# A change to a kernel

A Trainium2 kernel in raw Bass. Each change is traced through the code before it is run; then its result is given, and at the end why.

## The inputs

From the reference program:

~~~python
kernel_name = 'mk_decoder_postln_d1_seqx_r2_4d4750'
~~~

The reference program's inputs, by name, type and shape:

~~~text
x: float32 [16, 256, 512]
ctx_1024: float32 [16, 256, 512]
mask_BxSxS2_ik1: int32 [16, 256, 256]
L0_attn_Wq: float32 [1024, 512]
L0_attn_bq: float32 [1024]
L0_attn_Wk: float32 [1024, 512]
L0_attn_bk: float32 [1024]
L0_attn_Wv: float32 [1024, 512]
L0_attn_bv: float32 [1024]
L0_attn_Wo: float32 [512, 1024]
L0_attn_bo: float32 [512]
L0_xattn_Wv: float32 [512, 64]
L0_xattn_Wk: float32 [512, 64]
L0_xattn_Wq: float32 [512, 64]
L0_xattn_Wo: float32 [64, 512]
L0_xattn_bo: float32 [512]
L0_ffn_gate_weight: float32 [32, 512]
L0_ffn_gate_up_proj: float32 [32, 768, 512]
L0_ffn_down_proj: float32 [32, 512, 384]
~~~

## The kernel

This version passes the check below. Parts that the changes do not touch are left out, as marked.

~~~python
import concourse.bass as bass
from concourse import mybir
from contextlib import ExitStack
import math
F32 = mybir.dt.float32
F16 = mybir.dt.float16
I32 = mybir.dt.int32
ALU = mybir.AluOpType
ACT = mybir.ActivationFunctionType
AX = mybir.AxisListType
P = 128
B, S, D = 16, 256, 512
N = B * S
H, DK = 16, 64
E = H * DK
DC = D // P
EC = E // P
TT = S // P
NX, TOP, CAP, F = 32, 8, 512, 384
FC = F // P
CC = CAP // P
XD = 64
WGU = DC * 2 * F
WDN = FC * D
EPS = 1e-5
LOG_P_SCALE = math.log(4096.0)
SCORE = 1.0 / 8.0
W_SCALE = 256.0
P_SCALE = 4096.0
HV = DK + 1
PT = 4
PARTS = ((0, 0), (0, 1), (1, 0))
LOW, HIGH = 32, CAP // 32
QUARTERS = P // LOW
ROUND = 1.5 * 2 ** 28
HALF_CODE = N // 2
def count(b, per, c=0):
    return b * per + c
def past(eng, sem, value):
    if isinstance(value, int) and value <= 0:
        return
    eng.wait_ge(sem, value)
def wait_apart(eng, sem, value, held, times):
    if not isinstance(value, int):
        value = eng.snap(eng.to_reg(value))
    eng.wait_ge(held, times)
    past(eng, sem, value)
def waits_apart(eng, held, times, *waits):
    waits = [(sem, value if isinstance(value, int) else eng.snap(eng.to_reg(value))) for sem, value in waits]
    for sem, value in waits:
        eng.wait_ge(held, times)
        past(eng, sem, value)
def build(nc, xT, x_rows, ctxT, mask, wqT, wkT, wvT, woT, bq, bk, bv, bo,
          x_wv, x_wk, x_wq, x_wo, x_bo, gateT, wguT, wdnT, out):
    ctx = ExitStack()
    with ctx:
        def sb(name, shape, dt=F32):
            return ctx.enter_context(nc.sbuf_tensor(name, shape, dt))
        def sem(name):
            return ctx.enter_context(nc.semaphore(name))
        x2_rows = nc.dram_tensor("x2_rows", [N, D + NX], F32, kind="Internal").ap()
        acc_rows = nc.dram_tensor("acc_rows", [N + CAP, D], F32, kind="Internal").ap()
        XQ, XK, XV = slice(0, XD), slice(XD, 3 * XD), slice(3 * XD, 4 * XD)
        XG = slice(4 * XD, 4 * XD + NX)
        arena_wo = sb("arena_wo", [P, 3 * 2 * DC * E + 2 * EC * D], F16)
        arena_w = arena_wo[:, 0:3 * 2 * DC * E]
        arena_o = arena_wo[:, 3 * 2 * DC * E:]
        wqkv = arena_w[:, :].rearrange("p (w s c n) -> p w s c n", w=3, s=2, c=DC)
        wo = arena_o[:, :].rearrange("p (s c n) -> p s c n", s=2, c=EC)
        wx = sb("wx", [P, 2, DC, 4 * XD + NX], F16)
        wxo = sb("wxo", [P, 2, D], F16)
# ... lines 72 to 75 left out
        ident = sb("ident", [P, P])
        before = sb("before", [P, P], F16)
        ones = sb("ones", [P, P], F16)
        count_i = sb("count_i", [P, LOW + HIGH + TT], I32)
        token = sb("token", [P, TT])
        code = sb("code", [P, TT])
        low_no = sb("low_no", [P, LOW], F16)
        high_no = sb("high_no", [P, HIGH], F16)
# ... lines 84 to 106 left out
        xr, z, x1, x2 = (arena_r[:, k] for k in range(4))
        x2_parts = x1[:, :, :].rearrange("p t n -> p (t n)").bitcast(F16).rearrange("p (t s n) -> p t s n", t=TT, s=2)
        before_f32 = z[:, 0, 0:P]
        stats1 = sb("stats1", [P, TT, 6])
        mv1 = sb("mv1", [P, TT, 2])
        ve1 = sb("ve1", [P, TT])
        rstd1 = sb("rstd1", [P, TT])
        stats2 = sb("stats2", [P, TT, 6])
        mv2 = sb("mv2", [P, TT, 2])
        ve2 = sb("ve2", [P, TT])
# ... lines 117 to 121 left out
        x1T = sb("x1T", [P, 2, DC, S], F16)
        q2 = sb("q2", [P, 2, S], F16)
        k2 = sb("k2", [P, 2, S], F16)
        v2 = sb("v2", [P, 2, TT, XD], F16)
        p2 = sb("p2", [P, TT, S])
# ... lines 127 to 129 left out
        rden2 = sb("rden2", [P, TT])
        p2T = sb("p2T", [P, 2, 2, S], F16)
        o2 = sb("o2", [P, 2, S], F16)
        x2T = stage[:, 1, 1024:2048].bitcast(F16).rearrange("p (t m n) -> p t m n", t=TT, m=2 * DC)
        top_l = sb("top_l", [P, TT, 8])
        neg_l = sb("neg_l", [P, TT])
        ex = sb("ex", [P, TT, NX])
# ... lines 137 to 141 left out
        sel = sb("sel", [P, TT, NX], F16)
        sel_sum = sb("sel_sum", [P, 2, NX], F16)
# ... lines 144 to 146 left out
        place32 = sb("place32", [P, TT * NX])
        low_neg = sb("low_neg", [P, TT * NX], F16)
        high_one = sb("high_one", [P, TT * NX], F16)
        hots = stage[:, 1, 2048:4096].bitcast(F16)
        hot_low = hots[:, 0:TT * NX * LOW].rearrange("p (n a) -> p n a", a=LOW)
        hot_high = hots[:, TT * NX * LOW:TT * NX * (LOW + HIGH)].rearrange("p (n a) -> p n a", a=HIGH)
        slots = sb("slots", [P, NX, HIGH])
# ... lines 154 to 166 left out
                                         .rearrange("p (g t) -> p g t", g=GROUPS) for k in range(8, 12))
        NW = WGU + WDN
# ... lines 169 to 174 stand in the diff
        xg_parts = arena_p[:, :].bitcast(F16).rearrange("p (b c n) -> p b c n", b=2, c=CC)[:, :, :, 0:2 * D]
        xgT = [a[:, 0:2 * DC * CAP].rearrange("p (m n) -> p m n", m=2 * DC) for a in (arena_v, arena_x)]
# ... lines 177 to 179 left out
        bank = [ctx.enter_context(nc.psum_tensor(f"bank{i}", [P, 512], F32)) for i in range(8)]
        ps_qk = bank[0]
        ps_v = bank[1]
        ps_s = (bank[2:4], bank[4:6])
        ps_o = bank[6][:, 0:4 * HV].rearrange("p (g d) -> p g d", g=4)
        ps_x = bank[7]
        ps_gate = bank[7][:, 0:TT * NX].rearrange("p (t e) -> p t e", t=TT)
        ps_pos = bank[7][:, 0:TT * NX]
# ... lines 188 to 198 stand in the diff
        ld_w = [sem("ld_w0"), sem("ld_w1")]
        ld_setup = [sem(f"ld_setup{k}") for k in range(6)]
# ... lines 201 to 205 left out
        qk_mm, qk_hi, qk_lo = sem("qk_mm"), sem("qk_hi"), sem("qk_lo")
        s_mm, s_maxd, s_negd = sem("s_mm"), sem("s_maxd"), sem("s_negd")
        e_done, p_hi, p_lo = sem("e_done"), sem("p_hi"), sem("p_lo")
        p_turned = [sem(f"p_turned{k}") for k in range(PT)]
        v_mm, v_hi, v_lo = sem("v_mm"), sem("v_hi"), sem("v_lo")
        pv_mm, o_rden, o_done = sem("pv_mm"), sem("o_rden"), sem("o_done")
        o_hi, o_lo, o_turned = sem("o_hi"), sem("o_lo"), sem("o_turned")
        bv_hi, bv_lo, bv_mm, bo_done = sem("bv_hi"), sem("bv_lo"), sem("bv_mm"), sem("bo_done")
        wo_mm, xb_done = sem("wo_mm"), sem("xb_done")
        ln1, ln1_rstd, x1_done, x1b_done = sem("ln1"), sem("ln1_rstd"), sem("x1_done"), sem("x1b_done")
        x1t_mm, x1t_hi, x1t_lo = sem("x1t_mm"), sem("x1t_hi"), sem("x1t_lo")
        ct_hi, ct_lo = sem("ct_hi"), sem("ct_lo")
        kv_mm, kv_hi, kv_lo = sem("kv_mm"), sem("kv_hi"), sem("kv_lo")
        q2_mm, q2_hi, q2_lo = sem("q2_mm"), sem("q2_hi"), sem("q2_lo")
        s2_mm, mask_done, s2_dve = sem("s2_mm"), sem("mask_done"), sem("s2_dve")
        e2_done, r2_done, p2_done = sem("e2_done"), sem("r2_done"), sem("p2_done")
        t2_mm, t2_hi, t2_lo = sem("t2_mm"), sem("t2_hi"), sem("t2_lo")
        pv2_mm, o2_hi, o2_lo = sem("pv2_mm"), sem("o2_hi"), sem("o2_lo")
        out2_mm = sem("out2_mm")
        ln2, ln2_rstd, x2_done = sem("ln2"), sem("ln2_rstd"), sem("x2_done")
# ... lines 226 to 231 stand in the diff
        table = sem("table")
        from_done, cur_done = sem("from_done"), sem("cur_done")
# ... lines 234 to 236 left out
        ew_hi, ew_lo_gu, ew_lo_dn = sem("ew_hi"), sem("ew_lo_gu"), sem("ew_lo_dn")
# ... lines 238 to 249 left out
        N_CONST, N_CONSTV = 12, 7
        Q0, K0, V0, Q1, K1, V1, Q2, K2, O0, O1, X3, XO = range(12)
        SETUP = 12
        EH, EQ = E // 2, E // 4
        PIECES = {Q0: (0, 0, EQ), Q1: (0, EQ, EQ), Q2: (0, EH, EH), K0: (1, 0, EQ), K1: (1, EQ, EQ), K2: (1, EH, EH),
# ... lines 255 to 283 left out
        def rounds_apart(ramp, work, drain):
            ramp()
# ... lines 286 to 292 stand in the diff
            return ap[bass.ds(b * S, S), :].rearrange("(t p) n -> p t n", p=P)
        block = ctx.enter_context(nc.Block())
        @block.sync
        def _(sp):
# ... lines 297 to 299 left out
            def columns(n):
                w, at, width = PIECES[n]
# ... lines 302 to 332 left out
            def load_expert(e, place):
                sp.dma_start(stage[:, place, 0:WGU].rearrange("p (c f) -> p c f", c=DC),
                             wguT[e].rearrange("(c p) f -> p c f", p=P)).then_inc(ld_w[place], 16)
                sp.dma_start(stage[:, place, WGU:NW].rearrange("p (c n) -> p c n", c=FC),
                             wdnT[e].rearrange("(c p) n -> p c n", p=P)).then_inc(ld_w[place], 16)
# ... lines 338 to 375 left out
            def turn_x2(u):
                past(sp, gate_mm, u)
                sp.wait_ge(parts_hi, count(u, 1, 1))
                sp.wait_ge(parts_lo, count(u, 1, 1))
                for k in range(TT):
                    sp.dma_start_transpose(x2T[:, k], x2_parts[:, k].rearrange("p s n -> p (s n)")).then_inc(x2_turned, 16)
            def store_parts(u):
                sp.wait_ge(parts_lo, count(u, 1, 1))
                sp.dma_start(rows_of(x2_rows[:, 0:D], u), x1[:, :, :]).then_inc(st_parts, 16)
            def load_first():
                sp.wait_ge(pv_mm, B * EC)
# ... lines 387 to 395 stand in the diff
                turn_probs(0, 1)
# ... lines 397 to 480 left out
            def drain():
# ... lines 482 to 491 left out
                turn_x2(B - 2)
# ... lines 493 to 499 stand in the diff
                store_weights(B - 1)
            rounds_apart(ramp, work, drain)
            def turn_tokens(e, k, landed):
                used = count(e, FC, -FC)
# ... lines 504 to 511 left out
            def turn_first():
# ... lines 513 to 519 stand in the diff
            def next_but_one(e, place):
                sp.wait_ge(ew_lo_gu, count(e, 1, 1))
                sp.wait_ge(ew_lo_dn, count(e, 1, 1))
                load_expert(e + 2, place)
# ... lines 524 to 544 left out
        def _(pe):
            def split_mm(out_ap, lhs, rhs, chunks):
                for n, (a, c) in enumerate(PARTS):
                    for i in range(chunks):
                        mm = pe.matmul(out_ap, lhs(a, i), rhs(c, i),
                                       start=(n == 0 and i == 0), stop=(n == 2 and i == chunks - 1))
                return mm
            def half_mm(bank, lhs, rhs, chunks):
                per = chunks // 2
                for n, (a, c) in enumerate(PARTS):
                    for i in range(per):
                        for h in range(2):
                            mm = pe.matmul(bank[h * XD:(h + 1) * XD, 0:S], lhs(a, h * per + i), rhs(c, h * per + i),
                                           start=(n == 0 and i == 0), stop=(n == 2 and i == per - 1),
                                           skip_group_check=True)
                return mm
# ... lines 561 to 615 left out
            def project(b, t, head):
                if t == 0:
                    pe.wait_ge(o_turned, count(b, EC // 2 * 16, EC // 2 * 16))
                    if head:
                        pe.wait_ge(v_lo, count(b + 1, 4, 4))
                    else:
                        pe.wait_ge(x1t_lo, count(b - 1, TT, 1))
                else:
                    pe.wait_ge(ln1, count(b, 7, t))
                split_mm(ps_v[:, :], lambda a, i: oT[:, i // 2, 4 * (i % 2) + 2 * a + t, :],
# ... lines 626 to 639 stand in the diff
                pe.wait_ge(ln1, count(b, 7, TT))
                if isinstance(b, int) and b == 0:
                    pe.wait_ge(w_split_lo, SETUP)
                split_mm(ps_v[:, 0:S], lambda a, i: wx[:, a, i, XK],
                         lambda c, i: ct[:, c, i, :], DC)
                for t in range(TT):
                    mm = split_mm(ps_v[:, S + t * XD:S + (t + 1) * XD],
                                  lambda a, i: ct[:, a, i, t * P:(t + 1) * P], lambda c, i: wx[:, c, i, XV], DC)
# ... lines 648 to 697 stand in the diff
                pe.wait_ge(rt, count(b, RT, CODED))
                if route:
                    pe.wait_ge(ln2, count(b + 1, 7, TT))
                for e in range(NX):
                    for t in range(TT):
# ... lines 703 to 708 stand in the diff
                              start=True, stop=True).then_inc(warm, 1)
            def free_scores():
                pe.wait_ge(e_done, 2 * B * EC)
# ... lines 712 to 891 left out
            def drain():
# ... lines 893 to 906 left out
                keep_warm(WARM_ROUTE[0])
                cross_weigh(B - 2)
# ... lines 909 to 935 stand in the diff
            pe.wait_ge(warm, WARM_START)
            rounds(pe, ramp, work, drain)
            def up_gate(e, k, turned):
                pe.wait_ge(xg_turned[k], turned)
                pe.wait_ge(ew_lo_gu, count(e, 1, 1))
# ... lines 941 to 981 left out
        def _(act):
# ... lines 983 to 1020 left out
            def values_hi(b, g):
# ... lines 1022 to 1025 left out
                nc.scalar.activation(v[:, 0, t, half * H // 2:(half + 1) * H // 2, 0:DK],
                                     ps_v[:, :].rearrange("p (h d) -> p h d", d=DK), ACT.Copy,
                                     scale=1.0 / W_SCALE).then_inc(v_hi, 1)
            def split_bv():
                act.wait_ge(ld_bias, 48)
                nc.scalar.activation(bv_parts[:, 0, :], bqkv[:, 2, :], ACT.Copy, scale=W_SCALE).then_inc(bv_hi, 1)
            def x1_hi(b, t):
# ... lines 1033 to 1039 stand in the diff
                nc.scalar.activation(ct[:, 0, :, :], ct32[:, :, :], ACT.Copy).then_inc(ct_hi, 1)
            def kv2_hi(b):
                act.wait_ge(kv_mm, count(b, 1, 1))
                past(act, pv2_mm, count(b, 1))
                nc.scalar.activation(k2[:, 0, :], ps_v[:, 0:S], ACT.Copy, scale=1.0 / W_SCALE).then_inc(kv_hi, 1)
                nc.scalar.activation(v2[:, 0].rearrange("p t n -> p (t n)"), ps_v[:, S:S + TT * XD], ACT.Copy,
                                     scale=1.0 / W_SCALE).then_inc(kv_hi, 1)
# ... lines 1047 to 1053 stand in the diff
                    ins = nc.scalar.activation(p2[:, t, :], p2[:, t, :], ACT.Exp, bias=n2[:, t:t + 1],
                                               accum_out=den2[:, t:t + 1])
                ins.then_inc(e2_done, 1)
# ... lines 1057 to 1068 stand in the diff
            def weights_hi(e, k, part, place, loads):
                if part == GU:
# ... lines 1071 to 1083 stand in the diff
                act.wait_ge(qk_mm, B * EC)
                act.wait_ge(v_mm, B * 4)
# ... lines 1086 to 1268 left out
            def drain():
# ... lines 1270 to 1282 left out
                o2_high(B - 2)
                parts_high(B - 2)
# ... lines 1285 to 1299 stand in the diff
            def expert(e, k, ahead, loads):
                if ahead:
                    weights_hi(e + 1, 1 - k, GU, k, loads)
                for f in range(FC):
# ... lines 1304 to 1330 left out
        def _(dve):
            vec = nc.vector
            def low(dst, src, hi, scale=1.0):
                return vec.scalar_tensor_tensor(out=dst, in0=src, scalar=scale, in1=hi, op0=ALU.mult, op1=ALU.subtract)
# ... lines 1335 to 1381 left out
            def residual1(b, t):
                dve.wait_ge(wo_mm, count(b, TT, t + 1))
                if t == 0:
                    dve.wait_ge(xb_done, count(b, 1, 1))
                    past(dve, x1b_done, count(b, 1))
                    past(dve, ln2, count(b, 7))
                vec.scalar_tensor_tensor(out=z[:, t, :], in0=ps_v[:, :], scalar=1.0 / W_SCALE, in1=xr[:, t, :],
                                         op0=ALU.mult, op1=ALU.add).then_inc(ln1, 1)
            def moments(b, rows, stats, mv, ve, ln, before_it):
                for t in range(TT):
                    dve.wait_ge(ln, count(b, 7, t + 1))
                    vec.bn_stats(stats[:, t, :], rows[:, t, :]).then_inc(ln, 1)
                for t in range(TT):
                    wait_apart(dve, ln, count(b, 7, TT + t + 1), s_constv, N_CONSTV)
                    vec.bn_aggr(mv[:, t, :], stats[:, t, :]).then_inc(ln, 1)
                past(dve, before_it, count(b, 1))
                dve.wait_ge(ln, count(b, 7, 6))
                vec.tensor_scalar(ve[:, :], mv[:, :, 1], EPS, None, ALU.add).then_inc(ln, 1)
            def norm1(b):
                for t in range(TT):
                    if t == 0:
                        dve.wait_ge(ln1_rstd, count(b, 1, 1))
                        past(dve, st_parts, count(b, 16))
                        past(dve, x2_turned, count(b, TT * 16))
                    vec.scalar_tensor_tensor(out=x1[:, t, :], in0=z[:, t, :], scalar=mv1[:, t, 0:1],
                                             in1=rstd1[:, t:t + 1].to_broadcast([P, D]),
# ... lines 1408 to 1414 stand in the diff
                low(ct[:, 1, :, :], ct32[:, :, :], ct[:, 0, :, :]).then_inc(ct_lo, 1)
            def kv2_lo(b):
                dve.wait_ge(kv_hi, count(b, 2, 2))
                low(k2[:, 1, :], ps_v[:, 0:S], k2[:, 0, :], 1.0 / W_SCALE).then_inc(kv_lo, 1)
                low(v2[:, 1].rearrange("p t n -> p (t n)"), ps_v[:, S:S + TT * XD],
# ... lines 1420 to 1431 stand in the diff
                dve.wait_ge(s2_dve, count(b, 3, 2))
                vec.tensor_scalar(n2[:, :], m2[:, :], -1.0, None, ALU.mult).then_inc(s2_dve, 1)
# ... lines 1434 to 1451 stand in the diff
                    if t == 0:
                        dve.wait_ge(ln2_rstd, count(b, 1, 1))
                        past(dve, st_x2, count(b, 16))
                        past(dve, parts_lo, count(b, 1))
                    vec.tensor_scalar(x2[:, t, :], x1[:, t, :], mv2[:, t, 0:1], rstd2[:, t:t + 1],
                                      ALU.subtract, ALU.mult).then_inc(x2_done, 1)
            def step(b, n):
                past(dve, rt, count(b, RT, n))
            def parts_low(b):
                dve.wait_ge(parts_hi, count(b, 1, 1))
                vec.tensor_tensor(x2_parts[:, :, 1, :], x2[:, :, :], x2_parts[:, :, 0, :], ALU.subtract).then_inc(parts_lo, 1)
# ... lines 1463 to 1469 stand in the diff
                by_row = lambda ap: ap.unsqueeze(2).to_broadcast([P, TT, NX])
                dve.wait_ge(rt_exp, count(b, 1, 1))
                vec.reciprocal(rden_l[:, :], den_l[:, :]).then_inc(rt, 1)
                step(b, 4)
                vec.tensor_tensor(pr[:, :, :], ex[:, :, :], by_row(rden_l[:, :]), ALU.mult).then_inc(rt, 1)
# ... lines 1475 to 1485 left out
            def share(b):
# ... lines 1487 to 1489 left out
                vec.reciprocal(w_rsum[:, :], w_sum[:, :]).then_inc(rt, 1)
                step(b, 13)
                past(dve, st_w, count(b, 16))
                vec.scalar_tensor_tensor(out=w32[:, :, :], in0=pr[:, :, :], scalar=1.0 / W_SCALE, in1=by_row(w_rsum[:, :]),
# ... lines 1494 to 1505 stand in the diff
            def tell_low(b):
                step(b, 18)
                past(dve, slot_mm, count(b, 1))
                vec.tensor_tensor(hot_low[:, :, :], low_no[:, :].unsqueeze(1).to_broadcast([P, TT * NX, LOW]),
                                  low_neg[:, :].unsqueeze(2).to_broadcast([P, TT * NX, LOW]), ALU.is_equal).then_inc(rt, 1)
            def tell_high(b):
                vec.tensor_tensor(hot_high[:, :, :], high_no[:, :].unsqueeze(1).to_broadcast([P, TT * NX, HIGH]),
                                  high_one[:, :].unsqueeze(2).to_broadcast([P, TT * NX, HIGH]), ALU.is_equal).then_inc(rt, 1)
                vec.tensor_scalar(code[:, :], token[:, :], float(HALF_CODE), -2.0 * HALF_CODE - 1.0, ALU.is_gt, ALU.mult)\
                   .then_inc(rt, 1)
                step(b, 21)
                vec.tensor_tensor(code[:, :], code[:, :], token[:, :], ALU.add).then_inc(rt, 1)
                step(b, 22)
                for t in range(TT):
                    at = slice(t * NX, (t + 1) * NX)
                    vec.tensor_scalar(hot_high[:, at, :], hot_high[:, at, :], code[:, t:t + 1], None, ALU.mult).then_inc(rt, 1)
                vec.tensor_scalar(token[:, :], token[:, :], float(TT * P), None, ALU.add).then_inc(rt, 1)
            def add_slots(b):
                dve.wait_ge(slot_mm, count(b, 1, 1))
                if isinstance(b, int) and b == 0:
# ... lines 1526 to 1531 stand in the diff
                dve.wait_ge(slot_done, B)
                for q in range(QUARTERS):
                    vec.tensor_copy(slot_code[q * LOW:(q + 1) * LOW, at, :],
# ... lines 1535 to 1547 left out
                vec.tensor_copy(idx_from[:, at, :], tok0[:, at, :]).then_inc(table, 1)
                vec.tensor_tensor(idx_to[:, at, :], tok0[:, at, :], tok[:, at, :], ALU.add).then_inc(table, 1)
            def weights_lo(e, k, part, place, n, done):
                dve.wait_ge(ew_hi, count(e, 2, n))
# ... lines 1552 to 1557 stand in the diff
                weights_lo(e, k, slice(WGU, NW), place, 2, ew_lo_dn)
# ... lines 1559 to 1740 left out
            def drain():
# ... lines 1742 to 1754 left out
                q2_low(B - 2)
                heads_out(B - 1, 5)
                masked(B - 2)
# ... lines 1758 to 1811 stand in the diff
                if ahead:
                    gate_up_lo(e + 1, 1 - k, k)
                for f in range(FC):
# ... lines 1815 to 1847 left out
        def _(pool):
# ... lines 1849 to 1902 left out
            def normalise2(b):
                pool.wait_ge(r2_done, count(b, 1, 1))
                gp.tensor_tensor(p2[:, :, :], p2[:, :, :], rden2[:, :].unsqueeze(2).to_broadcast([P, TT, S]), ALU.mult)\
                  .then_inc(p2_done, 1)
# ... lines 1907 to 2029 left out
            def drain():
# ... lines 2031 to 2039 left out
                mask_rows(B - 1)
# ... lines 2041 to 2047 stand in the diff
            def column(dst, k, src, e, done):
# ... lines 2049 to 2114 left out
    rows = lambda m: a(m).reshape(N, -1)
# ... lines 2116 to 2131 left out
~~~

## The check

Each version is built for the chip and then run in the instruction-level simulator with its race detector on. The run must end, and the outputs must be finite and agree with the reference within bounds. A version can fail by a data race, a semaphore race, a deadlock, NaN or inf, wrong values, a read of memory that it has not written, or a refusal by the build. The simulator fills memory that was never written with NaN and refuses most reads of bytes that still belong to an earlier tile.

## Change 1, to the kernel above

~~~diff
--- before.py
+++ after.py
@@ -169,6 +169,8 @@
         ew = arena_w[:, 0:4 * NW].rearrange("p (b s n) -> p b s n", b=2, s=2)
         ew_gu = ew[:, :, :, 0:WGU].rearrange("p b s (c f) -> p b s c f", c=DC)
         ew_dn = ew[:, :, :, WGU:NW].rearrange("p b s (c n) -> p b s c n", c=FC)
+        second_gu = arena_o[:, 0:2 * WGU].bitcast(F32)
+        second_dn = arena_w[:, 4 * NW + 2 * FC * CAP:4 * NW + 2 * FC * CAP + 2 * WDN].bitcast(F32)
         hT = arena_w[:, 4 * NW:4 * NW + 2 * FC * CAP].rearrange("p (s f n) -> p s f n", s=2, f=FC)
         y = arena_o[:, :].bitcast(F32).rearrange("p (b c n) -> p b c n", b=2, c=CC)
         xg = arena_p[:, :].rearrange("p (b c n) -> p b c n", b=2, c=CC)
@@ -188,11 +190,15 @@
         ps_slot = bank[7][0:LOW, :].rearrange("p (e h) -> p e h", e=NX)
         ps_h = (bank[0:2], bank[2:4])
         ps_y = bank[4:8]
+        ps_x1_last, ps_x2_last = (bank[4], bank[5]), (bank[2], bank[4])
+        ps_x_last = bank[6]
+        ps_gate_last = ps_x_last[:, 0:TT * NX].rearrange("p (t e) -> p t e", t=TT)
+        ps_slot_last = bank[0][0:LOW, :].rearrange("p (e h) -> p e h", e=NX)
         FIRST = (slice(0, 2), slice(2, NX))
         ps_warm = bank[3]
         WARM_START = 16
-        WARM_ROUTE = (10, 12, 16)
-        WARM = (16, 16)
+        WARM_ROUTE = (10, 12)
+        WARM = (10, 14)
         WARM_FIRST = 24
         s_const = sem("s_const")
         s_constv = sem("s_constv")
@@ -226,6 +232,8 @@
         st_x2 = sem("st_x2")
         parts_hi, parts_lo, st_parts, x2_turned = sem("parts_hi"), sem("parts_lo"), sem("st_parts"), sem("x2_turned")
         gate_mm, rt_exp, rt = sem("gate_mm"), sem("rt_exp"), sem("rt")
+        x2t_mm, x2t_hi, x2t_lo = sem("x2t_mm"), sem("x2t_hi"), sem("x2t_lo")
+        told, slot_last = sem("told"), sem("slot_last")
         pos_mm, slot_mm, slot_done = sem("pos_mm"), sem("slot_mm"), sem("slot_done")
         st_w = sem("st_w")
         warm = sem("warm")
@@ -286,7 +294,14 @@
             for r in range(4, B):
                 work(r)
             drain()
-        x1_bank = (ps_v, ps_x)
+        def last(b):
+            return isinstance(b, int) and b == B - 1
+        def x1_bank(b, t):
+            return (ps_x1_last if last(b) else (ps_v, ps_x))[t]
+        def cross_bank(b):
+            return ps_x_last if last(b) else ps_x
+        def gate_bank(b):
+            return ps_gate_last if last(b) else ps_gate
         def cols(r):
             return bass.ds(r * S, S)
         def rows_of(ap, b):
@@ -387,9 +402,12 @@
                 sp.wait_ge(o_turned, B * EC // 2 * 16)
                 load_expert(0, 0)
             def load_second():
-                sp.wait_ge(ew_lo_gu, 1)
-                sp.wait_ge(ew_lo_dn, 1)
-                load_expert(1, 0)
+                sp.wait_ge(wo_mm, B * TT)
+                sp.wait_ge(ew_hi, 1)
+                sp.dma_start(second_gu.rearrange("p (c f) -> p c f", c=DC),
+                             wguT[1].rearrange("(c p) f -> p c f", p=P)).then_inc(ld_w[0], 16)
+                sp.dma_start(second_dn.rearrange("p (c n) -> p c n", c=FC),
+                             wdnT[1].rearrange("(c p) n -> p c n", p=P)).then_inc(ld_w[0], 16)
             def ramp():
                 turn_probs(0, 0)
                 cross_pieces()
@@ -493,7 +511,6 @@
                 store_parts(B - 2)
                 store_x2(B - 2)
                 load_second()
-                turn_x2(B - 1)
                 store_weights(B - 2)
                 store_x2(B - 1)
                 store_parts(B - 1)
@@ -513,7 +530,8 @@
                 for c in range(CC):
                     sp.wait_ge(ld_first[c], 16)
                     sp.dma_start_transpose(xgT[0][:, :, c * P:(c + 1) * P], xg_parts[:, 0, c, :]).then_inc(xg_turned[0], 16)
-            sp.wait_ge(slot_mm, B)
+            sp.wait_ge(slot_mm, B - 1)
+            sp.wait_ge(slot_last, 1)
             turn_first()
             load_expert(2, 1)
             turn_tokens(1, 1, 64)
@@ -626,14 +644,16 @@
                          lambda c, i: wo[:, c, i, :], EC).then_inc(wo_mm, 1)
             def turn_x1(b, t, fill):
                 pe.wait_ge(x1_done, count(b, TT, t + 1))
-                if t == 0:
+                if last(b):
+                    pe.wait_ge(e_done, 2 * B * EC)
+                elif t == 0:
                     pe.wait_ge(kv_lo, count(b, 2, 2))
                 elif fill:
                     pe.wait_ge(rt_exp, count(b - 1, 1, 1))
                 else:
                     pe.wait_ge(bo_done, 1)
                 for c in range(DC):
-                    mm = pe.transpose(x1_bank[t][:, c * P:(c + 1) * P], x1[:, t, c * P:(c + 1) * P], ident[:, :])
+                    mm = pe.transpose(x1_bank(b, t)[:, c * P:(c + 1) * P], x1[:, t, c * P:(c + 1) * P], ident[:, :])
                 mm.then_inc(x1t_mm, 1)
             def ctx_kv(b):
                 pe.wait_ge(ct_lo, count(b, 1, 1))
@@ -648,50 +668,64 @@
                 mm.then_inc(kv_mm, 1)
             def cross_q(b, fill):
                 pe.wait_ge(x1t_lo, count(b, TT, TT))
-                if fill:
+                if last(b):
+                    pe.wait_ge(o_done, B * EC)
+                elif fill:
                     pe.wait_ge(rt, count(b - 1, RT, POS_READ))
-                half_mm(ps_x, lambda a, i: wx[:, a, i, XQ], lambda c, i: x1T[:, c, i, :], DC).then_inc(q2_mm, 1)
+                half_mm(cross_bank(b), lambda a, i: wx[:, a, i, XQ], lambda c, i: x1T[:, c, i, :], DC).then_inc(q2_mm, 1)
             def cross_scores(b):
                 pe.wait_ge(q2_lo, count(b, 1, 1))
                 pe.wait_ge(kv_lo, count(b, 2, 1))
                 pe.wait_ge(s_const, N_CONST)
                 for t in range(TT):
-                    mm = split_mm(ps_x[:, t * S:(t + 1) * S], lambda a, i: q2[:, a, t * P:(t + 1) * P],
+                    mm = split_mm(cross_bank(b)[:, t * S:(t + 1) * S], lambda a, i: q2[:, a, t * P:(t + 1) * P],
                                   lambda c, i: k2[:, c, :], 1)
                 mm.then_inc(s2_mm, 1)
             def cross_turn(b):
                 pe.wait_ge(p2_done, count(b, 1, 1))
                 for c in range(2):
                     for t in range(TT):
-                        mm = pe.transpose(ps_x[:, c * S + t * P:c * S + (t + 1) * P],
+                        mm = pe.transpose(cross_bank(b)[:, c * S + t * P:c * S + (t + 1) * P],
                                           p2[:, t, c * P:(c + 1) * P], ident[:, :])
                 mm.then_inc(t2_mm, 1)
             def cross_weigh(b):
                 pe.wait_ge(t2_lo, count(b, 1, 1))
-                half_mm(ps_x, lambda a, i: v2[:, a, i, :], lambda c, i: p2T[:, c, i, :], 2).then_inc(pv2_mm, 1)
+                half_mm(cross_bank(b), lambda a, i: v2[:, a, i, :], lambda c, i: p2T[:, c, i, :], 2).then_inc(pv2_mm, 1)
             def cross_project(b, t):
                 if t == 0:
                     pe.wait_ge(o2_lo, count(b, 1, 1))
                 else:
                     pe.wait_ge(ln2, count(b, 7, t))
                 pe.wait_ge(s_const, N_CONST)
-                split_mm(ps_x[:, :], lambda a, i: o2[:, a, t * P:(t + 1) * P], lambda c, i: wxo[:, c, :], 1)\
+                split_mm(cross_bank(b)[:, :], lambda a, i: o2[:, a, t * P:(t + 1) * P], lambda c, i: wxo[:, c, :], 1)\
                     .then_inc(out2_mm, 1)
+            def turn_last(t):
+                pe.wait_ge(x2_done, count(B - 1, TT, t + 1))
+                pe.wait_ge(x1t_lo, B * TT)
+                for c in range(DC):
+                    mm = pe.transpose(ps_x2_last[t][:, c * P:(c + 1) * P], x2[:, t, c * P:(c + 1) * P], ident[:, :])
+                mm.then_inc(x2t_mm, 1)
             def gate(b, fill):
-                if fill:
-                    pe.wait_ge(slot_done, count(b - 1, 1, 1))
-                pe.wait_ge(x2_turned, count(b, TT * 16, TT * 16))
+                if last(b):
+                    pe.wait_ge(ln2, count(b, 7, TT))
+                else:
+                    if fill:
+                        pe.wait_ge(slot_done, count(b - 1, 1, 1))
+                    pe.wait_ge(x2_turned, count(b, TT * 16, TT * 16))
                 for t in range(TT):
-                    mm = split_mm(ps_gate[:, t, :], lambda a, i: x2T[:, t, a * DC + i, :],
+                    if last(b):
+                        pe.wait_ge(x2t_lo, t + 1)
+                    mm = split_mm(gate_bank(b)[:, t, :], lambda a, i: x2T[:, t, a * DC + i, :],
                                   lambda c, i: wx[:, c, i, XG], DC)
                 mm.then_inc(gate_mm, 1)
             def positions(b, route):
                 if route:
                     pe.wait_ge(x1t_lo, count(b + 1, TT, TT))
                 pe.wait_ge(rt, count(b, RT, 11))
+                place = ps_x_last if last(b) else ps_pos
                 for t in range(TT):
-                    pe.matmul(ps_pos[:, t * NX:(t + 1) * NX], before[:, :], sel[:, t, :], start=True, stop=False)
-                    mm = pe.matmul(ps_pos[:, t * NX:(t + 1) * NX], ones[:, :], sel_sum[:, t, :],
+                    pe.matmul(place[:, t * NX:(t + 1) * NX], before[:, :], sel[:, t, :], start=True, stop=False)
+                    mm = pe.matmul(place[:, t * NX:(t + 1) * NX], ones[:, :], sel_sum[:, t, :],
                                    start=False, stop=True)
                 mm.then_inc(pos_mm, 1)
             def fill_slots(b, route):
@@ -703,6 +737,14 @@
                         mm = pe.matmul(ps_slot[:, e, :], hot_low[:, t * NX + e, :], hot_high[:, t * NX + e, :],
                                        start=(t == 0), stop=(t == TT - 1))
                 mm.then_inc(slot_mm, 1)
+            def fill_last():
+                pe.wait_ge(qk_hi, B * EC)
+                for t in range(TT):
+                    pe.wait_ge(told, (5, 8)[t])
+                    for e in range(NX):
+                        mm = pe.matmul(ps_slot_last[:, e, :], hot_low[:, t * NX + e, :], hot_high[:, t * NX + e, :],
+                                       start=(t == 0 and e == 0), stop=(t == TT - 1 and e == NX - 1), skip_group_check=True)
+                mm.then_inc(slot_last, 1)
             def keep_warm(times):
                 for _ in range(times):
                     pe.matmul(ps_warm[:, :], ones[:, :], ones[:, :].unsqueeze(1).to_broadcast([P, 4, P]),
@@ -909,27 +951,28 @@
                 cross_project(B - 2, 0)
                 cross_project(B - 2, 1)
                 project(B - 1, 0, False)
+                project(B - 1, 1, False)
                 fill_slots(B - 3, True)
-                project(B - 1, 1, False)
                 ctx_kv(B - 1)
-                gate(B - 2, True)
-                keep_warm(WARM_ROUTE[1])
                 turn_x1(B - 1, 0, True)
                 turn_x1(B - 1, 1, True)
+                gate(B - 2, True)
+                cross_q(B - 1, True)
                 positions(B - 2, True)
-                cross_q(B - 1, True)
                 cross_scores(B - 1)
-                keep_warm(WARM_ROUTE[2])
+                keep_warm(WARM_ROUTE[1])
                 cross_turn(B - 1)
                 cross_weigh(B - 1)
                 cross_project(B - 1, 0)
                 cross_project(B - 1, 1)
+                keep_warm(WARM[0])
+                turn_last(0)
+                turn_last(1)
+                gate(B - 1, True)
                 fill_slots(B - 2, True)
-                keep_warm(WARM[0])
-                gate(B - 1, True)
                 positions(B - 1, False)
                 keep_warm(WARM[1])
-                fill_slots(B - 1, False)
+                fill_last()
                 keep_warm(WARM_FIRST)
             pe.wait_ge(s_const, N_CONST)
             keep_warm(WARM_START)
@@ -1033,7 +1076,7 @@
                 act.wait_ge(x1t_mm, count(b, TT, t + 1))
                 past(act, q2_mm, count(b, 1))
                 nc.scalar.activation(x1T[:, 0, :, t * P:(t + 1) * P],
-                                     x1_bank[t][:, :].rearrange("p (c n) -> p c n", c=DC), ACT.Copy).then_inc(x1t_hi, 1)
+                                     x1_bank(b, t)[:, :].rearrange("p (c n) -> p c n", c=DC), ACT.Copy).then_inc(x1t_hi, 1)
             def split_ctx(b):
                 act.wait_ge(ld_ctx, count(b, 16, 16))
                 past(act, kv_mm, count(b, 1))
@@ -1047,7 +1090,7 @@
             def q2_high(b):
                 act.wait_ge(q2_mm, count(b, 1, 1))
                 past(act, s2_mm, count(b, 1))
-                nc.scalar.activation(q2[:, 0, :], ps_x[:, 0:S], ACT.Copy, scale=1.0 / W_SCALE).then_inc(q2_hi, 1)
+                nc.scalar.activation(q2[:, 0, :], cross_bank(b)[:, 0:S], ACT.Copy, scale=1.0 / W_SCALE).then_inc(q2_hi, 1)
             def exp2(b):
                 act.wait_ge(s2_dve, count(b, 3, 3))
                 for t in range(TT):
@@ -1057,12 +1100,12 @@
             def turned2_hi(b):
                 act.wait_ge(t2_mm, count(b, 1, 1))
                 past(act, pv2_mm, count(b, 1))
-                nc.scalar.activation(p2T[:, 0].rearrange("p c n -> p (c n)"), ps_x[:, :], ACT.Copy,
+                nc.scalar.activation(p2T[:, 0].rearrange("p c n -> p (c n)"), cross_bank(b)[:, :], ACT.Copy,
                                      scale=P_SCALE).then_inc(t2_hi, 1)
             def o2_high(b):
                 act.wait_ge(pv2_mm, count(b, 1, 1))
                 past(act, out2_mm, count(b, TT))
-                nc.scalar.activation(o2[:, 0, :], ps_x[:, 0:S], ACT.Copy, scale=1.0 / P_SCALE).then_inc(o2_hi, 1)
+                nc.scalar.activation(o2[:, 0, :], cross_bank(b)[:, 0:S], ACT.Copy, scale=1.0 / P_SCALE).then_inc(o2_hi, 1)
             W0 = 32 + 48
             W1 = 48
             GU, DN = slice(0, WGU), slice(WGU, NW)
@@ -1071,13 +1114,22 @@
                     act.wait_ge(ld_w[place], loads)
                     past(act, y_mm, count(e, CC, -CC))
                 nc.scalar.activation(ew[:, k, 0, part], stage[:, place, part], ACT.Copy, scale=W_SCALE).then_inc(ew_hi, 1)
+            def second_hi():
+                act.wait_ge(ld_w[0], 64)
+                nc.scalar.activation(ew[:, 1, 0, GU], second_gu, ACT.Copy, scale=W_SCALE).then_inc(ew_hi, 1)
+                nc.scalar.activation(ew[:, 1, 0, DN], second_dn, ACT.Copy, scale=W_SCALE).then_inc(ew_hi, 1)
+            def x2_high(t):
+                act.wait_ge(x2t_mm, t + 1)
+                act.wait_ge(gate_mm, B - 1)
+                nc.scalar.activation(x2T[:, t, 0:DC, :], ps_x2_last[t][:, :].rearrange("p (c n) -> p c n", c=DC),
+                                     ACT.Copy).then_inc(x2t_hi, 1)
             def parts_high(b):
                 act.wait_ge(x2_done, count(b, TT, TT))
                 nc.scalar.activation(x2_parts[:, :, 0, :], x2[:, :, :], ACT.Copy).then_inc(parts_hi, 1)
             def gate_exp(b):
                 act.wait_ge(rt, count(b, RT, 3))
                 for t in range(TT):
-                    ins = nc.scalar.activation(ex[:, t, :], ps_gate[:, t, :], ACT.Exp, bias=neg_l[:, t:t + 1], scale=1.0 / W_SCALE,
+                    ins = nc.scalar.activation(ex[:, t, :], gate_bank(b)[:, t, :], ACT.Exp, bias=neg_l[:, t:t + 1], scale=1.0 / W_SCALE,
                                                accum_out=den_l[:, t:t + 1])
                 ins.then_inc(rt_exp, 1)
             def free_weights():
@@ -1285,15 +1337,16 @@
                 weights_hi(0, 0, GU, 0, 32)
                 weights_hi(0, 0, DN, 0, 32)
                 kv2_hi(B - 1)
-                gate_exp(B - 2)
                 x1_hi(B - 1, 0)
                 x1_hi(B - 1, 1)
+                gate_exp(B - 2)
                 q2_high(B - 1)
                 exp2(B - 1)
                 turned2_hi(B - 1)
                 o2_high(B - 1)
-                weights_hi(1, 1, GU, 0, 64)
-                weights_hi(1, 1, DN, 0, 64)
+                second_hi()
+                x2_high(0)
+                x2_high(1)
                 parts_high(B - 1)
                 gate_exp(B - 1)
             rounds(act, ramp, work, drain)
@@ -1408,7 +1461,7 @@
                                              op0=ALU.subtract, op1=ALU.mult).then_inc(x1_done, 1)
             def x1_lo(b, t):
                 dve.wait_ge(x1t_hi, count(b, TT, t + 1))
-                low(x1T[:, 1, :, t * P:(t + 1) * P], x1_bank[t][:, :].rearrange("p (c n) -> p c n", c=DC),
+                low(x1T[:, 1, :, t * P:(t + 1) * P], x1_bank(b, t)[:, :].rearrange("p (c n) -> p c n", c=DC),
                     x1T[:, 0, :, t * P:(t + 1) * P]).then_inc(x1t_lo, 1)
             def split_ctx(b):
                 dve.wait_ge(ct_hi, count(b, 1, 1))
@@ -1420,12 +1473,12 @@
                     v2[:, 0].rearrange("p t n -> p (t n)"), 1.0 / W_SCALE).then_inc(kv_lo, 1)
             def q2_low(b):
                 dve.wait_ge(q2_hi, count(b, 1, 1))
-                low(q2[:, 1, :], ps_x[:, 0:S], q2[:, 0, :], 1.0 / W_SCALE).then_inc(q2_lo, 1)
+                low(q2[:, 1, :], cross_bank(b)[:, 0:S], q2[:, 0, :], 1.0 / W_SCALE).then_inc(q2_lo, 1)
             def masked(b):
                 dve.wait_ge(s2_mm, count(b, 1, 1))
                 dve.wait_ge(mask_done, count(b, 1, 1))
                 past(dve, t2_mm, count(b, 1))
-                vec.scalar_tensor_tensor(out=p2[:, :, :], in0=ps_x[:, :].rearrange("p (t k) -> p t k", t=TT), scalar=SCORE,
+                vec.scalar_tensor_tensor(out=p2[:, :, :], in0=cross_bank(b)[:, :].rearrange("p (t k) -> p t k", t=TT), scalar=SCORE,
                                          in1=mask_add[:, :, :], op0=ALU.mult, op1=ALU.add).then_inc(s2_dve, 1)
                 dve.wait_ge(s2_dve, count(b, 3, 1))
                 vec.tensor_reduce(m2[:, :], p2[:, :, :], AX.X, ALU.max).then_inc(s2_dve, 1)
@@ -1434,18 +1487,23 @@
             def row_scales2(b):
                 dve.wait_ge(e2_done, count(b, 1, 1))
                 vec.reciprocal(rden2[:, :], den2[:, :]).then_inc(r2_done, 1)
+            def normalise_last():
+                row_scales2(B - 1)
+                dve.wait_ge(r2_done, B)
+                vec.tensor_tensor(p2[:, :, :], p2[:, :, :], rden2[:, :].unsqueeze(2).to_broadcast([P, TT, S]), ALU.mult)\
+                   .then_inc(p2_done, 1)
             def turned2_lo(b):
                 dve.wait_ge(t2_hi, count(b, 1, 1))
-                low(p2T[:, 1].rearrange("p c n -> p (c n)"), ps_x[:, :], p2T[:, 0].rearrange("p c n -> p (c n)"),
+                low(p2T[:, 1].rearrange("p c n -> p (c n)"), cross_bank(b)[:, :], p2T[:, 0].rearrange("p c n -> p (c n)"),
                     P_SCALE).then_inc(t2_lo, 1)
             def o2_low(b):
                 dve.wait_ge(o2_hi, count(b, 1, 1))
-                low(o2[:, 1, :], ps_x[:, 0:S], o2[:, 0, :], 1.0 / P_SCALE).then_inc(o2_lo, 1)
+                low(o2[:, 1, :], cross_bank(b)[:, 0:S], o2[:, 0, :], 1.0 / P_SCALE).then_inc(o2_lo, 1)
             def residual2(b, t):
                 dve.wait_ge(out2_mm, count(b, TT, t + 1))
                 if t == 0:
                     dve.wait_ge(x1b_done, count(b, 1, 1))
-                vec.scalar_tensor_tensor(out=x1[:, t, :], in0=ps_x[:, :], scalar=1.0 / W_SCALE, in1=z[:, t, :],
+                vec.scalar_tensor_tensor(out=x1[:, t, :], in0=cross_bank(b)[:, :], scalar=1.0 / W_SCALE, in1=z[:, t, :],
                                          op0=ALU.mult, op1=ALU.add).then_inc(ln2, 1)
             def norm2(b):
                 for t in range(TT):
@@ -1463,7 +1521,7 @@
             def gate_max(b):
                 wait_apart(dve, gate_mm, count(b, 1, 1), s_constv, N_CONSTV)
                 for t in range(TT):
-                    vec.max(top_l[:, t, :], ps_gate[:, t, :]).then_inc(rt, 1)
+                    vec.max(top_l[:, t, :], gate_bank(b)[:, t, :]).then_inc(rt, 1)
                 step(b, 2)
                 vec.tensor_scalar(neg_l[:, :], top_l[:, :, 0], -1.0 / W_SCALE, None, ALU.mult).then_inc(rt, 1)
             def choose(b):
@@ -1494,12 +1552,13 @@
                                          op0=ALU.mult, op1=ALU.mult).then_inc(rt, 1)
             def places(b):
                 flat = lambda ap: ap.rearrange("p t e -> p (t e)")
+                pos = ps_x_last[:, 0:TT * NX] if last(b) else ps_pos
                 dve.wait_ge(pos_mm, count(b, 1, 1))
                 vec.scalar_tensor_tensor(out=sel_sum[:, 0, :], in0=left[:, 1, :], scalar=-1.0, in1=sel_sum[:, 1, :],
                                          op0=ALU.is_equal, op1=ALU.add).then_inc(rt, 1)
-                vec.tensor_scalar(place32[:, :], ps_pos[:, :], 0.5 - LOW / 2, ROUND, ALU.add, ALU.add).then_inc(rt, 1)
+                vec.tensor_scalar(place32[:, :], pos[:, :], 0.5 - LOW / 2, ROUND, ALU.add, ALU.add).then_inc(rt, 1)
                 step(b, 16)
-                vec.scalar_tensor_tensor(out=low_neg[:, :], in0=place32[:, :], scalar=-ROUND, in1=ps_pos[:, :],
+                vec.scalar_tensor_tensor(out=low_neg[:, :], in0=place32[:, :], scalar=-ROUND, in1=pos[:, :],
                                          op0=ALU.add, op1=ALU.subtract).then_inc(rt, 1)
                 vec.scalar_tensor_tensor(out=high_one[:, :], in0=place32[:, :], scalar=LOW - ROUND, in1=flat(sel[:, :, :]),
                                          op0=ALU.add, op1=ALU.mult).then_inc(rt, 1)
@@ -1526,6 +1585,68 @@
                     dve.wait_ge(st_zero, 16)
                 past(dve, slot_done, count(b, 1))
                 vec.tensor_tensor(slots[0:LOW, :, :], slots[0:LOW, :, :], ps_slot[:, :, :], ALU.add).then_inc(slot_done, 1)
+            def low_part(b, t):
+                at = slice(t * NX, (t + 1) * NX)
+                if t == 0:
+                    step(b, 18)
+                    past(dve, slot_mm, count(b, 1))
+                return vec.tensor_tensor(hot_low[:, at, :], low_no[:, :].unsqueeze(1).to_broadcast([P, NX, LOW]),
+                                         low_neg[:, at].unsqueeze(2).to_broadcast([P, NX, LOW]), ALU.is_equal)
+            def high_part(at, width):
+                return vec.tensor_tensor(hot_high[:, at, :], high_no[:, :].unsqueeze(1).to_broadcast([P, width, HIGH]),
+                                         high_one[:, at].unsqueeze(2).to_broadcast([P, width, HIGH]), ALU.is_equal)
+            def code_sign():
+                return vec.tensor_scalar(code[:, :], token[:, :], float(HALF_CODE), -2.0 * HALF_CODE - 1.0, ALU.is_gt, ALU.mult)
+            def code_sum():
+                return vec.tensor_tensor(code[:, :], code[:, :], token[:, :], ALU.add)
+            def coded(t):
+                at = slice(t * NX, (t + 1) * NX)
+                return vec.tensor_scalar(hot_high[:, at, :], hot_high[:, at, :], code[:, t:t + 1], None, ALU.mult)
+            def tell_high_only(b):
+                high_part(slice(0, TT * NX), TT * NX).then_inc(rt, 1)
+                code_sign().then_inc(rt, 1)
+                step(b, 21)
+                code_sum().then_inc(rt, 1)
+            def tell_code(b, t):
+                step(b, 22)
+                coded(t).then_inc(rt, 1)
+                if t == TT - 1:
+                    vec.tensor_scalar(token[:, :], token[:, :], float(TT * P), None, ALU.add).then_inc(rt, 1)
+            def code_last():
+                step(B - 2, 25)
+                code_sign().then_inc(told, 1)
+                dve.wait_ge(told, 1)
+                code_sum().then_inc(told, 1)
+            def tell_last(t):
+                at = slice(t * NX, (t + 1) * NX)
+                low_part(B - 1, t).then_inc(told, 1)
+                high_part(at, NX).then_inc(told, 1)
+                dve.wait_ge(told, (4, 7)[t])
+                coded(t).then_inc(told, 1)
+            def parts_half(t):
+                if t == 0:
+                    dve.wait_ge(parts_hi, B)
+                return vec.tensor_tensor(x2_parts[:, t, 1, :], x2[:, t, :], x2_parts[:, t, 0, :], ALU.subtract)
+            def x2_low(t):
+                dve.wait_ge(x2t_hi, t + 1)
+                low(x2T[:, t, DC:2 * DC, :], ps_x2_last[t][:, :].rearrange("p (c n) -> p c n", c=DC),
+                    x2T[:, t, 0:DC, :]).then_inc(x2t_lo, 1)
+            def stats_first(rows, stats, ln):
+                dve.wait_ge(ln, count(B - 1, 7, 1))
+                vec.bn_stats(stats[:, 0, :], rows[:, 0, :])
+            def moments_rest(rows, stats, mv, ve, ln, before_it):
+                dve.wait_ge(ln, count(B - 1, 7, 2))
+                vec.bn_stats(stats[:, 1, :], rows[:, 1, :]).then_inc(ln, 2)
+                wait_apart(dve, ln, count(B - 1, 7, 4), s_constv, N_CONSTV)
+                for t in range(TT):
+                    vec.bn_aggr(mv[:, t, :], stats[:, t, :]).then_inc(ln, 1)
+                past(dve, before_it, B - 1)
+                dve.wait_ge(ln, count(B - 1, 7, 6))
+                vec.tensor_scalar(ve[:, :], mv[:, :, 1], EPS, None, ALU.add).then_inc(ln, 1)
+            def add_last():
+                dve.wait_ge(slot_last, 1)
+                dve.wait_ge(slot_done, B - 1)
+                vec.tensor_tensor(slots[0:LOW, :, :], slots[0:LOW, :, :], ps_slot_last[:, :, :], ALU.add).then_inc(slot_done, 1)
             def tables(k):
                 at = FIRST[k]
                 width = at.stop - at.start
@@ -1552,6 +1673,10 @@
                 if n == 1:
                     past(dve, y_mm, count(e, CC, -CC))
                 low(ew[:, k, 1, part], stage[:, place, part], ew[:, k, 0, part], W_SCALE).then_inc(done, 1)
+            def second_lo():
+                dve.wait_ge(ew_hi, 4)
+                low(ew[:, 1, 1, 0:WGU], second_gu, ew[:, 1, 0, 0:WGU], W_SCALE).then_inc(ew_lo_gu, 1)
+                low(ew[:, 1, 1, WGU:NW], second_dn, ew[:, 1, 0, WGU:NW], W_SCALE).then_inc(ew_lo_dn, 1)
             def gate_up_lo(e, k, place):
                 weights_lo(e, k, slice(0, WGU), place, 1, ew_lo_gu)
             def down_lo(e, k, place):
@@ -1758,54 +1883,62 @@
                 row_scales2(B - 2)
                 heads_out(B - 1, 6)
                 heads_out(B - 1, 7)
+                split_ctx(B - 1)
                 turned2_lo(B - 2)
                 o2_low(B - 2)
                 residual2(B - 2, 0)
                 residual2(B - 2, 1)
                 moments(B - 2, x1, stats2, mv2, ve2, ln2, ln2_rstd)
                 tell_low(B - 3)
-                tell_high(B - 3)
                 residual1(B - 1, 0)
                 norm2(B - 2)
+                stats_first(z, stats1, ln1)
+                tell_high(B - 3)
+                parts_low(B - 2)
+                residual1(B - 1, 1)
+                moments_rest(z, stats1, mv1, ve1, ln1, ln1_rstd)
                 add_slots(B - 3)
-                parts_low(B - 2)
-                split_ctx(B - 1)
-                gate_up_lo(0, 0, 0)
-                residual1(B - 1, 1)
-                moments(B - 1, z, stats1, mv1, ve1, ln1, ln1_rstd)
-                gate_max(B - 2)
                 kv2_lo(B - 1)
                 norm1(B - 1)
+                x1_lo(B - 1, 0)
+                gate_max(B - 2)
+                x1_lo(B - 1, 1)
                 choose(B - 2)
-                x1_lo(B - 1, 0)
-                x1_lo(B - 1, 1)
+                q2_low(B - 1)
                 share(B - 2)
                 places(B - 2)
-                down_lo(0, 0, 0)
-                q2_low(B - 1)
                 masked(B - 1)
-                tell_low(B - 2)
-                row_scales2(B - 1)
+                low_part(B - 2, 0)
+                normalise_last()
+                low_part(B - 2, 1).then_inc(rt, 1)
                 turned2_lo(B - 1)
+                tell_high_only(B - 2)
                 o2_low(B - 1)
+                tell_code(B - 2, 0)
                 residual2(B - 1, 0)
-                tell_high(B - 2)
+                stats_first(x1, stats2, ln2)
+                tell_code(B - 2, 1)
                 residual2(B - 1, 1)
-                moments(B - 1, x1, stats2, mv2, ve2, ln2, ln2_rstd)
-                add_slots(B - 2)
+                moments_rest(x1, stats2, mv2, ve2, ln2, ln2_rstd)
                 norm2(B - 1)
-                parts_low(B - 1)
+                code_last()
+                x2_low(0)
+                x2_low(1)
                 gate_max(B - 1)
+                parts_half(0)
                 choose(B - 1)
                 share(B - 1)
                 places(B - 1)
-                tell_low(B - 1)
-                tell_high(B - 1)
-                add_slots(B - 1)
+                tell_last(0)
+                tell_last(1)
+                add_slots(B - 2)
+                parts_half(1).then_inc(parts_lo, 1)
+                add_last()
                 tables(0)
                 tables(1)
-                gate_up_lo(1, 1, 0)
-                down_lo(1, 1, 0)
+                gate_up_lo(0, 0, 0)
+                down_lo(0, 0, 0)
+                second_lo()
             dve.wait_ge(s_constv, N_CONSTV)
             rounds(dve, ramp, work, drain)
             def expert(e, k, ahead):
@@ -2041,7 +2174,6 @@
                 add_bias(B - 1)
                 rstd(B - 2, ln2, rstd2, ve2, ln2_rstd, x2_done)
                 rstd(B - 1, ln1, rstd1, ve1, ln1_rstd, x1_done)
-                normalise2(B - 1)
                 add_bias2(B - 1)
                 rstd(B - 1, ln2, rstd2, ve2, ln2_rstd, x2_done)
             rounds(pool, ramp, work, drain)
~~~

### Trace

1. Hunks, in order.
   - `second_gu` and `second_dn` are fp32 views of arena_o and the arena_w tail.
   - Last-batch PSUM homes: banks 4/5 (x1 turn), 6 (cross, gate, positions), 2/4 (x2 turn), 0 (slots). The warm counts change.
   - New semaphores: x2t_mm, x2t_hi, x2t_lo, told, slot_last.
   - `x1_bank`, `cross_bank` and `gate_bank` become functions of b.
   - SP: `load_second` has new targets and waits, `turn_x2(B - 1)` is gone, and slot waits become B-1 plus slot_last.
   - PE: new `turn_last` and `fill_last`, and a reordered drain.
   - ACT: `second_hi`, `x2_high`, moved `gate_exp(B - 2)`.
   - DVE: split moments, `normalise_last`, split tells, `add_last`, `second_lo`.
   - Pool: `normalise2(B - 1)` removed.

2. Do the new views fit? WGU = 4·2·384 = 3072, WDN = 3·512 = 1536, NW = 4608. `second_gu` takes 6144 of arena_o's 2·8·512 = 8192 fp16 elements. `second_dn` starts at 18432 + 3072 = 21504 and ends at 24576; arena_w holds 3·2·4·1024 = 24576. The end is exact, hT ends at 21504 and ew at 18432, so nothing overlaps.

3. Are those bytes free when the DMA lands? wo is read by `project`, and `wo_mm >= B*TT` covers all 32 groups. The wqkv tail needs the v matmuls finished. `ew_hi >= 1` comes from `weights_hi(0, ...)`, which itself overwrites wqkv; the ACT waits `qk_mm, B * EC` and `v_mm, B * 4` stand in the printed lines just after `free_weights`, though its call site is left out.

4. ld_w[0]: expert 0 gives 32, the second load 64. Could its early increments meet the wait for 32? It is issued only after ew_hi ≥ 1, thus after ACT passed that wait, and the DN part has no ld_w wait. The total stays 64.

5. Does y (all of arena_o) overwrite `second_gu` before `second_lo` reads it? Expert 0's y needs y_mm, which needs hidden activations; the DVE expert's `for f in range(FC)` work follows `second_lo` on the FIFO DVE. Its body is left out, but that chain supplies the order. Stage place 0 is refilled only after both ew_lo counts reach 2.

6. PSUM for the last batch.
   - Banks 4/5: `e_done, 2 * B * EC` covers every score read.
   - Bank 6: `o_done, B * EC` covers ps_o; later reuses wait on q2_lo, p2_done, t2_lo, o2_lo and ln2 in turn.
   - Gate in bank 6 waits `ln2, count(b, 7, TT)`, so residual2(1) has read it. positions waits rt 11, after gate_max and gate_exp.
   - Does the hidden part of choose read ps_gate, missing the new bank? The old `turn_x1` overwrote bank 7 after rt_exp alone, before choose finished; a later read would have been destroyed. So choose works from SBUF.
   - x2 turn: bank 2 was score space, and bank 4's x1_lo read is covered by `x1t_lo, B * TT`. keep_warm stays in bank 3.

7. `fill_last` waits qk_hi. Is the read of bank 0 ordered? The `qk_hi` wait covers it, and the final scores consume both halves on PE before pv_mm and o_done. Ordered.

8. `fill_last` start only at t = 0, e = 0. By the Trainium skill's PSUM page, first_mm clears the bank's bits for the quadrant written, and later matmuls overwrite clear columns and add on set ones. 32 experts × 16 columns = 512, partitions 0–31: t = 0 overwrites disjoint columns, t = 1 adds. Correct sums. No group from elsewhere opens in bank 0 between.

9. told by hand: code_sign 1, code_sum 2, low 3, high 4, coded(0) 5, low 6, high 7, coded(1) 8. PE waits 5 and 8; DVE waits 4 and 7. For B-2 on rt: places end at 18, low_part(1) 19, high 20, sign 21, sum 22, coded 23 and 24, token 25. `code_last` waits 25. low_part(0)'s missing increment is carried by the later DVE instruction.

10. ln for B-1: residuals 1, 2; `bn_stats` t = 1 adds 2, giving 4; aggr 5, 6; ve 7. stats_first has no increment, yet aggr waits for 4, raised by a later instruction on the strict-FIFO DVE, so stats row 0 is complete. Other waits on ln, such as 1 and 2, keep their meaning. An increment of 2 on a compute instruction is unusual: the Trainium skill's main page says compute semaphores increment by 1, but `then_inc` takes a value, so some build risk remains.

11. p2_done is now raised by DVE for the last time. Could it precede Pool's B-1th? masked(B-1) waits `t2_mm` ≥ B-1, and cross_turn(B-2) waited p2_done = B-1. Ordered. normalise_last waits e2_done and `r2_done, B`, so p2 and rden2 are ready; its operands are SBUF, legal on DVE.

12. Deadlock walk.
   - PE project(B-1,1) needs residual1(B-1,0), placed before tell_high(B-3); fill_slots(B-3) follows on PE, and add_slots(B-3) follows on DVE.
   - DVE split_ctx(B-1) moved up: the ACT half must lie in the left-out lines before o2_high(B-2), which through cross_weigh(B-2) needs turned2_lo(B-2), now behind split_ctx(B-1) on DVE.
   - norm1(B-1) needs st_parts and x2_turned of B-2; both are issued on SP before load_second.
   - turn_x1 0, 1, then gate(B-2): DVE x1_lo(0), gate_max, x1_lo(1); ACT x1_hi twice, then gate_exp. cross_q waits for x1_lo(1), after gate on PE. positions waits rt 11; q2_low needs cross_q and then ACT's q2_high, and PE issues cross_q before positions. No cycle.
   - second_hi waits for 64, whose load depends on work already done. x2_high, x2_low, gate(B-1) follow. add_slots(B-2) comes after tell_last(1), which needs slot_mm ≥ B-1 from fill_slots(B-2), issued on PE before positions(B-1).
   - parts_half(0) waits parts_hi B, and ACT runs parts_high before gate_exp(B-1).

13. x2T for the last batch: chunks 0–3 hold hi, 4–7 low, as `a * DC + i` reads. x2_high waits `gate_mm, B - 1`, so gate(B-2) has read it and the DMA transposes into it have landed; x2_low is ordered by x2t_hi. load_expert(2,1) overwrites x2T and hots only after slot_last, issued after gate(B-1) on PE. A left-out wait for x2_turned at B·32 cannot be excluded; none is printed.

14. add_last waits slot_last and `slot_done, B - 1`, raising slot_done to B for tables. store_parts(B-1) waits parts_lo = B, raised by parts_half(1) after parts_half(0) in FIFO order.

15. Weighing: no fault stands on the printed lines. The riskiest access is the DMA into `second_dn` and `second_gu`, closed by `sp.wait_ge(wo_mm, B * TT)` and `sp.wait_ge(ew_hi, 1)`. Remaining risk: the bank 0 reuse under the race detector, the increment of 2, and left-out waits. The forecast is a pass.

Verdict before the run: it passes the check (chance of passing: 77 in 100).

### Result

The version passed the check. It also gave the right result on a Trainium2 chip.

## Why change 1 passed

A near version failed with a semaphore race:

~~~text
SemaphoreRace: SP (I-1198) increments semaphore 102:ld_w0 from 32 to 48 and is not ordered after Activation (I-7744)'s wait for it >= 32, which can be met by SP (I-1186) (incremented it to 16), SP (I-1187) (incremented it to 32) and also by SP (I-1187) (incremented it to 32) and this update: on hardware the wait may pass after either.
~~~

From that version to this one:

~~~diff
--- before.py
+++ after.py
@@ -404,4 +404,5 @@
             def load_second():
                 sp.wait_ge(wo_mm, B * TT)
+                sp.wait_ge(ew_hi, 1)
                 sp.dma_start(second_gu.rearrange("p (c f) -> p c f", c=DC),
                              wguT[1].rearrange("(c p) f -> p c f", p=P)).then_inc(ld_w[0], 16)
~~~

The change could most easily have broken at the shared counter `ld_w[0]`. Expert 0's two DMAs raise it to 32, which `weights_hi(0, 0, GU, 0, 32)` awaits, and `load_second` raises it to 64 for `second_hi`. The line that keeps this right is `sp.wait_ge(ew_hi, 1)`: the first `ew_hi` increment belongs to the activation behind ACT's wait for 32, so SP issues the second load only after that wait has passed.

The near version had only `sp.wait_ge(wo_mm, B * TT)`, which orders SP after PE's last output projection and not after ACT's wait for 32. The message shows the result: SP (I-1198) takes `ld_w0` from 32 to 48, unordered after Activation (I-7744)'s wait for 32, which I-1186 and I-1187 were meant to fill. The rule is in the message, and the Trainium skill's DMA page gives the reason: with two DMAs in flight on one semaphore, early engine completions of the later one can fill the count before the earlier has landed. Stale weights on a chip are thus possible for the near version (not run).

Before the change, `sp.wait_ge(ew_lo_gu, 1)` and `sp.wait_ge(ew_lo_dn, 1)` gave this order, since each low part follows `ew_hi`.

The trace in hindsight. The forecast was right. Step 4 decided it: it asked whether the second load's increments could meet the wait for 32, and closed with `ew_hi` ≥ 1, which the near version's message confirms. Step 15 names the same line, though for the memory reuse rather than the counter.



Step 3 leaned on an unprinted call site, step 5 on the left-out expert body for the order of `y` against `second_lo`, and step 12 on an unseen ACT half of `split_ctx(B - 1)`. The passing check settles the open doubts for this build: bank 0's reuse, the increment of 2 on `ln`, and a hidden wait on the removed last `x2_turned`.

To carry over. When a change issues a DMA earlier on a semaphore that an earlier load also raises, check that the issuer first waits for the earlier load's full count, or for something done after the consumer's wait on that count. A wait on work that follows neither does not give that order.
